# A change to a kernel

A Trainium2 kernel in Tile for eight cores. Each change is traced through the code before it is run; then its result is given, and at the end why.

## The inputs

From the reference program:

~~~python
kernel_name = 'mk_seq_postln_d2_jaxref_r8_2ad373'
~~~

The reference program's inputs, by name, type and shape, before any split over the cores:

~~~text
L0_attn_x: bfloat16 [1, 1024, 256]
L0_attn_Wq: bfloat16 [16, 256, 16]
L0_attn_bq: bfloat16 [16, 16]
L0_attn_Wk: bfloat16 [16, 256, 16]
L0_attn_bk: bfloat16 [16, 16]
L0_attn_Wv: bfloat16 [16, 256, 16]
L0_attn_bv: bfloat16 [16, 16]
L0_attn_Wo: bfloat16 [256, 256]
L0_attn_bo: bfloat16 [256]
L0_ffn_w_router: bfloat16 [8, 256]
L0_ffn_wg: bfloat16 [8, 128, 256]
L0_ffn_wu: bfloat16 [8, 128, 256]
L0_ffn_wd: bfloat16 [8, 256, 128]
L0_ffn_sw_gate: bfloat16 [512, 256]
L0_ffn_sw_up: bfloat16 [512, 256]
L0_ffn_sw_down: bfloat16 [256, 512]
L0_ffn_gate_w: bfloat16 [1, 256]
L1_attn_wq: bfloat16 [256, 256]
L1_attn_wk: bfloat16 [256, 256]
L1_attn_wv: bfloat16 [256, 256]
L1_attn_wo: bfloat16 [256, 256]
L1_ffn_Wg: bfloat16 [256, 4]
L1_ffn_bg: bfloat16 [4]
L1_ffn_W1: bfloat16 [4, 256, 1024]
L1_ffn_W2: bfloat16 [4, 1024, 256]
~~~

## The kernel

This version passes the check below. Parts that the changes do not touch are left out, as marked.

~~~python
import numpy as np
import concourse.bass as bass
from concourse import mybir
F32 = mybir.dt.float32
F16 = mybir.dt.float16
BF16 = mybir.dt.bfloat16
I32 = mybir.dt.int32
AF = mybir.ActivationFunctionType
OP = mybir.AluOpType
AX = mybir.AxisListType
CORES = ("core_a", "core_b", "hbm")
GROUPS = [list(range(8))]
# ... lines 13 to 29 left out
def kernel(tc, ins, outs):
    nc = tc.nc
    out = outs[0]
    V, A, G, PE, SP = nc.vector, nc.scalar, nc.gpsimd, nc.tensor, nc.sync
    rope_d = nc.inline_tensor(_rope_tables(), name="rope_tables")
    PSUM = bass.MemoryType.PSUM
    with (
        tc.tile_pool(name="consts", bufs=1) as cp,
        tc.tile_pool(name="work", bufs=1) as wp,
        tc.tile_pool(name="pt", bufs=3) as ptp,
        tc.tile_pool(name="ps_s", bufs=2, space=PSUM) as ps_s,
        tc.tile_pool(name="ps_acc", bufs=1, space=PSUM) as ps_acc,
        tc.tile_pool(name="ps_m", bufs=2, space=PSUM) as ps_m,
        tc.manual_schedule(engines={mybir.EngineType.PE, mybir.EngineType.Activation, mybir.EngineType.DVE, mybir.EngineType.SP}),
    ):
        x_sb = cp.tile([128, 8, 256], BF16, name="x_sb")
        xv = ins["L0_attn_x"][0].rearrange("(t p) c -> p t c", p=128)
        wqk = cp.tile([128, 8, 2, 16], BF16, name="wqk")
        wv0 = cp.tile([128, 2, 2, 16], BF16, name="wv0")
        bvb = cp.tile([128, 32], BF16, name="bvb")
        brow = cp.tile([128, 128], BF16, name="brow")
        SP.dma_start(out=x_sb[:, 0:4, :], in_=xv[:, 0:4, :])
        scratch = cp.tile([128, 512], BF16, name="scratch")
# ... lines 53 to 55 left out
        SP.dma_start(out=wqk[:, 0:4:2].rearrange("p h k d -> p h (k d)"), in_=ins["L0_attn_Wq"].rearrange("h (p k) d -> p h (k d)", p=128))
        SP.dma_start(out=wqk[:, 4:8:2].rearrange("p h k d -> p h (k d)"), in_=ins["L0_attn_Wk"].rearrange("h (p k) d -> p h (k d)", p=128))
        bcols = brow[0:1, :].rearrange("o (j h d) -> o j h d", j=2, h=2)
        SP.dma_start(out=bcols[:, 0, :, 0:16], in_=ins["L0_attn_bq"][:, :].rearrange("(o h) d -> o h d", o=1))
        SP.dma_start(out=bcols[:, 1, :, 0:16], in_=ins["L0_attn_bk"][:, :].rearrange("(o h) d -> o h d", o=1))
        SP.dma_start(out=x_sb[:, 4:8, :], in_=xv[:, 4:8, :])
        SP.dma_start(out=wv0[:].rearrange("p h k d -> p h (k d)"), in_=ins["L0_attn_Wv"].rearrange("h (p k) d -> p h (k d)", p=128))
        SP.dma_start(out=bvb[:], in_=ins["L0_attn_bv"][:, :].rearrange("h d -> (h d)").rearrange("(o f) -> o f", o=1).to_broadcast([128, 32]))
        ones_c = cp.tile([128, 1], BF16, name="ones_c")
        V.memset(ones_c[:], 1.0)
        warm = cp.tile([128, 1], F32, name="warm")
        A.activation(warm[:], scratch[:, 0:1], AF.Exp)
        qbd0 = cp.tile([128, 2, 1024], F16, name="qbd0")
        kT = cp.tile([128, 1024], F16, name="kT")
        V.memset(kT[:], 0.0)
        V.memset(qbd0[:], 0.0)
        idb = cp.tile([128, 128], BF16, name="idb")
        G.memset(idb[:], 1.0)
        G.affine_select(out=idb[:], in_=idb[:], pattern=[[-1, 128]], base=0, channel_multiplier=1, compare_op=OP.is_equal, fill=0.0)
        v0 = wp.tile([128, 8, 2, 17], F16, name="v0")
        G.memset(v0[:], 1.0)
        tri = cp.tile([128, 128], BF16, name="tri")
        G.memset(tri[:], 1.0)
        G.affine_select(out=tri[:], in_=tri[:], pattern=[[1, 128]], base=0, channel_multiplier=-1, compare_op=OP.is_ge, fill=0.0)
        idh = cp.tile([128, 128], F16, name="idh")
        G.tensor_copy(idh[:], idb[:])
        hm = cp.tile([128, 8, 128], F16, name="hm")
        G.memset(hm[:], 1.0)
        G.affine_select(out=hm[:], in_=hm[:], pattern=[[-16, 8], [0, 128]], base=0, channel_multiplier=1, compare_op=OP.is_ge, fill=0.0)
        G.affine_select(out=hm[:], in_=hm[:], pattern=[[16, 8], [0, 128]], base=15, channel_multiplier=-1, compare_op=OP.is_ge, fill=0.0)
        hmask = hm[:, :, 0]
        ones_r = cp.tile([1, 128], BF16, name="ones_r")
        G.memset(ones_r[:], 1.0)
        mhalf = cp.tile([128, 1], F32, name="mhalf")
        G.memset(mhalf[:], -0.5)
        idf = cp.tile([128, 128], F32, name="idf")
        G.tensor_copy(idf[:], idb[:])
        def pe_warm(n, cols, src=None):
            src = scratch if src is None else src
            ps = ps_s.tile([128, 2, 512], F32, tag="s", name="pwarm")
            for _ in range(n):
                PE.matmul(ps[:, 0, 0:cols], lhsT=src[:, 0:128], rhs=src[:, 0:cols], start=True, stop=True)
        pe_warm(5, 512)
        wg_n = cp.tile([128, 8, 256], BF16, name="wg_n")
        wu_n = cp.tile([128, 8, 256], BF16, name="wu_n")
        wd_n = cp.tile([128, 8, 2, 128], BF16, name="wd_n")
        sg_n = cp.tile([128, 4, 256], BF16, name="sg_n")
        su_n = cp.tile([128, 4, 256], BF16, name="su_n")
        sd_n = cp.tile([128, 2, 4, 128], BF16, name="sd_n")
        SP.dma_start(out=sg_n[:], in_=ins["L0_ffn_sw_gate"].rearrange("(b p) h -> p b h", p=128))
        SP.dma_start(out=su_n[:], in_=ins["L0_ffn_sw_up"].rearrange("(b p) h -> p b h", p=128))
        SP.dma_start(out=sd_n[:], in_=ins["L0_ffn_sw_down"].rearrange("(j p) (b i) -> p j b i", p=128, b=4))
        SP.dma_start(out=wg_n[:], in_=ins["L0_ffn_wg"].rearrange("e i h -> i e h"))
        SP.dma_start(out=wu_n[:], in_=ins["L0_ffn_wu"].rearrange("e i h -> i e h"))
        for e in range(0, 8, 4):
            SP.dma_start(out=wd_n[:, e:e + 4].rearrange("p e j i -> p (e j) i"), in_=ins["L0_ffn_wd"][e:e + 4].rearrange("e (j p) i -> p (e j) i", p=128))
        pid = SP.partition_id()
        x_own = cp.tile([128, 256], BF16, name="x_own")
        SP.dma_start(out=x_own[:], in_=ins["L0_attn_x"][0, bass.ds(pid * 128, 128), :])
        rope = cp.tile([128, 2, 128], F32, name="rope")
        SP.dma_start(out=rope[:], in_=rope_d[bass.ds(pid * 128, 128), :].rearrange("p (a t) -> p a t", a=2))
        wo0 = cp.tile([128, 2, 256], BF16, name="wo0")
        SP.dma_start(out=wo0[:], in_=ins["L0_attn_Wo"].rearrange("(k p) n -> p k n", p=128))
        bo = cp.tile([1, 256], BF16, name="bo")
        SP.dma_start(out=bo[:], in_=ins["L0_attn_bo"][:].rearrange("(o f) -> o f", o=1))
        router_n = cp.tile([9, 256], BF16, name="router_n")
        SP.dma_start(out=router_n[0:8, :], in_=ins["L0_ffn_w_router"][:, :])
        SP.dma_start(out=router_n[8:9, :], in_=ins["L0_ffn_gate_w"][:, :])
        l1n = {}
# ... lines 125 to 134 stand in the diff
            ps = ps_m.tile([128, len(blocks), 128], BF16, tag="m", name="tp")
            for i, b in enumerate(blocks):
                PE.transpose(ps[:, i, :], b, idb[:])
            copy(dst, ps[:])
        def vcopy(o, i):
            V.tensor_copy(o, i)
        def acopy(o, i):
            A.copy(o, i)
        def normalize(acc, dst, n):
            r = wp.tile([128, n], F32, name="rden", bufs=2)
            V.reciprocal(r[:], acc[:, :, 16])
            V.tensor_tensor(dst, acc[:, :, 0:16], r[:].unsqueeze(2).to_broadcast([128, n, 16]), op=OP.mult)
        def peaks(nq, nk, n):
            pn = ps_acc.tile([16, 2, 128], F32, tag="acc", name="pn")
            PE.matmul(pn[0:n, 0, :], lhsT=nq, rhs=idb[:], start=True, stop=True)
            PE.matmul(pn[0:n, 1, :], lhsT=nk, rhs=idb[:], start=True, stop=True)
            return pn
        def exceeds(pn, n, name):
            mx = wp.tile([16, 2], F32, name=name + "_mx")
            V.tensor_reduce(mx[0:n], pn[0:n], axis=AX.X, op=OP.max)
            big = wp.tile([16, 1], BF16, name=name + "_big")
            V.tensor_scalar(big[0:n], mx[0:n, 0:1], mx[0:n, 1:2], 16.0 * SAFE_SQ, op0=OP.mult, op1=OP.is_gt)
            pc = ps_acc.tile([1, 1], F32, tag="acc", name="pcnt")
            PE.matmul(pc[:], lhsT=big[0:n], rhs=ones_c[0:n, :], start=True, stop=True)
            fl = wp.tile([1, 1], I32, name=name)
            V.tensor_scalar(fl[:], pc[:], 0.5, None, op0=OP.is_gt)
            return fl
        def exact_head(scores, values, dst, mask):
            ps = ps_s.tile([128, 1024], F32, tag="s", name="x_ps")
            scores(ps)
            s = wp.tile([128, 1024], F32, name="x_s")
            if mask is None:
                V.tensor_copy(s[:], ps[:])
            else:
                V.tensor_tensor(s[:], ps[:], mask, op=OP.add)
            m = wp.tile([128, 1], F32, name="x_m")
            V.tensor_reduce(m[:], s[:], axis=AX.X, op=OP.max)
            V.tensor_scalar(m[:], m[:], -0.25, None, op0=OP.mult)
            p = wp.tile([128, 8, 128], BF16, name="x_p")
            A.activation(p[:].rearrange("p a b -> p (a b)"), s[:], AF.Exp, bias=m[:], scale=0.25)
            pT = wp.tile([128, 8, 128], BF16, name="x_pT")
            transpose_blocks([p[:, i, :] for i in range(8)], pT[:], vcopy)
            a = ps_m.tile([128, 1, 17], F32, tag="m", name="x_a")
            for i in range(8):
                PE.matmul(a[:, 0, :], lhsT=pT[:, i, :], rhs=values(i), start=i == 0, stop=i == 7)
            normalize(a[:], dst.unsqueeze(1), 1)
        bqk = cp.tile([128, 1], F32, name="bqk")
        wqc = cp.tile([128, 2, 8, 16], BF16, name="wqc")
        xT = wp.tile([128, 2, 1024], BF16, name="xT")
        def x_transposes(half):
            ps = []
            for k in range(2):
                p = ps_s.tile([128, 4, 128], BF16, tag="s", name="xtp") if half == 0 else ps_acc.tile([128, 4, 128], BF16, tag=("acc", "acc2")[k], name="xtp1")
                for t in range(4):
                    PE.transpose(p[:, t, :], x_sb[:, 4 * half + t, k:256:2], idb[:])
                ps.append(p)
            for k in range(2):
                (acopy if k else vcopy)(xT[:, k, 512 * half:512 * half + 512], ps[k][:].rearrange("p t c -> p (t c)"))
        def qk(c0, n):
            pq = ps_m.tile([128, n], F32, tag="m", name="pq")
# ... lines 195 to 197 left out
        def values(half):
            pv = ps_m.tile([128, 4, 2, 16], F32, tag="m", name="pv")
            for t in range(4):
                tok = slice(512 * half + 128 * t, 512 * half + 128 * t + 128)
                for k in range(2):
                    PE.matmul(pv[:, t], lhsT=xT[:, k, tok], rhs=wv0[:, :, k, :], start=k == 0, stop=k == 1)
            V.tensor_tensor(v0[:, 4 * half:4 * half + 4, :, 0:16], pv[:], bvb[:].rearrange("p (h d) -> p h d", h=2).unsqueeze(1).to_broadcast([128, 4, 2, 16]), op=OP.add)
        def put_k(c0, ps):
            V.tensor_scalar(kT[0:64, c0:c0 + ps.shape[1]], ps[64:128, :], bqk[64:128, :], None, op0=OP.add)
        def put_q(h, c0, ps, eng):
            r = slice(32 * h, 32 * h + 32)
            dst, src = qbd0[r, h, c0:c0 + ps.shape[1]], ps[r, :]
            if eng is A:
                A.activation(dst, src, AF.Identity, bias=bqk[r, :])
            else:
                V.tensor_scalar(dst, src, bqk[r, :], None, op0=OP.add)
        segs = [[(0, 0, 4)], [(1, 1, 3), (3, 3, 1)], [(2, 2, 2), (6, 6, 2)], [(5, 5, 3), (7, 7, 1)], [(4, 4, 4)], [(0, 4, 4)], [(1, 4, 4)], [(2, 4, 4)], [(3, 4, 4)]]
        acc0 = [ps_acc.tile([128, 4, 2, 17], F32, tag="acc", name="acc0a"), ps_acc.tile([128, 4, 2, 17], F32, tag="acc2", name="acc0b")]
# ... lines 216 to 218 left out
        def scores0(i):
            sts[i] = st = ps_s.tile([128, 2, 512], F32, tag="s", name="st")
            off = 0
            for kb, qb, n in segs[i]:
                for h in range(2):
                    PE.matmul(st[:, h, off:off + 128 * n], lhsT=kT[:, 128 * kb:128 * kb + 128], rhs=qbd0[:, h, 128 * qb:128 * (qb + n)], start=True, stop=True)
                off += 128 * n
        def exps0(i):
            pts[i] = pt = ptp.tile([128, 2, 4, 128], BF16, tag="pt", name="pt")
            A.activation(pt[:].rearrange("p h s q -> p h (s q)"), sts[i][:], AF.Exp, scale=0.25)
            slot = 0
            for kb, qb, n in segs[i]:
                if kb == qb:
                    V.tensor_tensor(pt[:, :, slot, :], pt[:, :, slot, :], tri[:].unsqueeze(1).to_broadcast([128, 2, 128]), op=OP.mult)
                slot += n
        def apply0(i):
            todo = []
            slot = 0
            for kb, qb, n in segs[i]:
                todo += [(kb == qb + j, slot + j, kb, qb + j) for j in range(n)]
                slot += n
            for _, sl, kb, qb in sorted(todo):
                g = qb // 4
                for h in range(2):
                    left[g] -= 1
                    PE.matmul(
                        acc0[g][:, qb % 4, h, :], lhsT=pts[i][:, h, sl, :], rhs=v0[:, kb, h, :],
                        start=seen[g], stop=left[g] == 0, skip_group_check=True,
# ... lines 247 to 255 left out
        jobs = [
# ... lines 257 to 260 left out
        for k in range(2):
            jobs.append(([wg_n[:, e, k * 128:(k + 1) * 128] for e in range(8)], wgT[:, k]))
        for k in range(2):
            jobs.append(([wu_n[:, e, k * 128:(k + 1) * 128] for e in range(8)], wuT[:, k]))
        for b in range(2):
            jobs.append(([wd_n[:, 4 * b + e, j, :] for e in range(4) for j in range(2)], wdT[:, 4 * b:4 * b + 4].rearrange("p e j i -> p (e j) i")))
        part = {}
        def half_job(i, p):
            blocks, dst = jobs[i]
            if p == 0:
                part[i] = ps_m.tile([128, 8, 128], BF16, tag="m", name="tp")
            for j in range(4 * p, 4 * p + 4):
                PE.transpose(part[i][:, j, :], blocks[j], idb[:])
# ... lines 274 to 279 stand in the diff
        V.tensor_copy(wqc[:].rearrange("p k j d -> p j k d"), wqk[:])
        V.tensor_copy(bqk[:], pb[:])
        pqa, pqb = qk(0, 256), qk(256, 256)
        put_k(0, pqa[:])
        put_q(0, 256, pqb[:], A)
        put_q(0, 0, pqa[:], V)
        put_q(1, 256, pqb[:], A)
        put_q(1, 0, pqa[:], V)
        A.activation(kT[0:64, 256:512], pqb[64:128, :], AF.Identity, bias=bqk[64:128, :])
        x_transposes(1)
        scores0(0)
        pqc = qk(512, 512)
        put_k(512, pqc[:])
        put_q(0, 512, pqc[:], V)
        exps0(0)
# ... lines 295 to 353 stand in the diff
            first = wp.tile([128, 8], F32, name="first")
            G.iota(first[:], pattern=[[128, 8]], base=0, channel_multiplier=0, allow_small_or_imprecise_dtypes=True)
            hide = wp.tile([128, 1024], F32, name="hide")
            with tc.For_i(0, 8, 1) as qb:
                V.tensor_scalar(hide[:], ahead[:], first[:, bass.ds(qb, 1)], -1.0e30, op0=OP.is_gt, op1=OP.mult)
                for h in range(2):
                    def scores(ps, h=h):
                        for c in range(2):
                            PE.matmul(ps[:, 512 * c:512 * c + 512], lhsT=qbd0[:, h, bass.ds(qb * 128, 128)], rhs=kT[:, 512 * c:512 * c + 512], start=True, stop=True)
                    exact_head(scores, lambda i, h=h: v0[:, i, h, :], y_mine[:].rearrange("p q f -> p (q f)")[:, bass.ds(qb * 32 + 16 * h, 16)], hide[:])
        A.activation(warm[:], mhalf[:], AF.Silu)
        y_all = wp.tile([128, 8, 32], F16, name="y_all")
        with tc.collective(replica_groups=GROUPS, shared_outs=[y_all[:]], sems=1) as cc:
# ... lines 367 to 381 stand in the diff
            SP.dma_start(out=w1[:, e], in_=ins["L1_ffn_W1"][e].rearrange("(k p) h -> p k h", p=128))
        for e in range(4):
            SP.dma_start(out=w2[:, e], in_=ins["L1_ffn_W2"][e].rearrange("(b p) d -> p b d", p=128))
        def to_T(src16, name):
            ps = ps_m.tile([128, 2, 128], F16, tag="m", name="xps")
            for k in range(2):
                PE.transpose(ps[:, k, :], src16[:, k * 128:(k + 1) * 128], idh[:])
            t = wp.tile([128, 2, 128], F16, name=name)
            V.tensor_copy(t[:], ps[:])
            return t
        def layer_norm(r, name, full=True):
# ... lines 393 to 398 left out
            V.tensor_scalar(ve[:], mv[:, 1:2], 1e-5, None, op0=OP.add)
            G.tensor_tensor(rstd[:], ve[:], mhalf[:], op=OP.pow)
            hi = wp.tile([128, 256], F16 if full else BF16, name=name + "h")
            V.tensor_scalar(hi[:], r, mv[:, 0:1], rstd[:], op0=OP.subtract, op1=OP.mult)
            if not full:
                return hi
            nmr = wp.tile([128, 1], F32, name="nmr")
            V.tensor_scalar(nmr[:], mv[:, 0:1], rstd[:], -1.0, op0=OP.mult, op1=OP.mult)
            xT = to_T(hi[:], name + "T")
            x32 = wp.tile([128, 256], F32, name=name)
            A.activation(x32[:], r, AF.Identity, bias=nmr[:], scale=rstd[:])
            lo = wp.tile([128, 256], F16, name=name + "l")
            V.tensor_tensor(lo[:], x32[:], hi[:], op=OP.subtract)
            return hi, x32, lo, xT
# ... lines 413 to 425 stand in the diff
            pg = ps_s.tile([128, 2, 4, 128], F32, tag="s", name="pg")
            gT, uT = (sgT, suT) if c == 0 else (wgT[:, :, 4 * c - 4:4 * c], wuT[:, :, 4 * c - 4:4 * c])
            for j, wT in ((0, gT), (1, uT)):
                for e in range(4):
                    for k in range(2):
                        PE.matmul(pg[:, j, e, :], lhsT=wT[:, k, e, :], rhs=x1T[:, k, :], start=k == 0, stop=k == 1)
            pgs.append(pg)
        sils, hus = [], []
        def silu_up(c):
            sil = wp.tile([128, 4, 128], F32, name="sil", bufs=2)
            sils.append(sil)
            A.activation(sil[:], pgs[c][:, 0], AF.Silu)
            hu = wp.tile([128, 4, 128], F32, name="hu", bufs=2)
            hus.append(hu)
            V.tensor_tensor(hu[:], pgs[c][:, 1], sil[:], op=OP.mult)
        pcs, hcs = [], []
        def spread(c):
            pc = ps_m.tile([128, 4, 128], F32, tag="m", name="pc")
            pcs.append(pc)
            for e in range(4 if c else 1):
                col = 4 * c - 4 + e if c else 8
                PE.matmul(pc[:, e, :], lhsT=comb[:, col:col + 1].to_broadcast([128, 128]), rhs=idh[:], start=True, stop=True)
        def combine(c):
            hc = wp.tile([128, 4, 128], F16, name="hc", bufs=2)
            hcs.append(hc)
            V.tensor_tensor(hc[:], hus[c][:], pcs[c][:] if c else pcs[c][:, 0:1, :].to_broadcast([128, 4, 128]), op=OP.mult)
# ... lines 452 to 455 left out
        acc_f = ps_acc.tile([128, 256], F32, tag="acc2", name="acc_f")
        gate_up(0)
        x1lT = to_T(x1l[:], "x1lT")
        lg = ps_m.tile([128, 9], F32, tag="m", name="lg")
        for i, (xt, k) in enumerate(((x1T, 0), (x1T, 1), (x1lT, 0), (x1lT, 1))):
            PE.matmul(lg[:], lhsT=xt[:, k, :], rhs=wrT[:, k, :], start=i == 0, stop=i == 3)
        top = wp.tile([128, 8], F32, name="top")
        V.max(top[:], lg[:, 0:8])
        nm = wp.tile([128, 1], F32, name="nm")
        V.tensor_scalar(nm[:], top[:, 0:1], top[:, 1:2], -0.5, op0=OP.add, op1=OP.mult)
        msk = wp.tile([128, 9], F32, name="msk")
        G.memset(msk[:, 8:9], 0.5)
# ... lines 468 to 497 stand in the diff
            G.memset(t[:], 0.0)
            for k in range(2):
# ... lines 500 to 506 stand in the diff
            for j, w in enumerate((l1T[n][:], l1T[n + "r"])):
                for k in range(2):
                    PE.matmul(pa[:, j, :], lhsT=w[:, k, 128 * g:128 * g + 128], rhs=x2T[:, k, :], start=k == 0, stop=k == 1)
            t1 = wp.tile([128, 2, 128], F32, name="rt1", bufs=2)
            V.tensor_tensor(t1[:], pa[:], rope[:], op=OP.mult)
            V.tensor_tensor(dst, t1[:, 0, :], t1[:, 1, :], op=OP.add)
        kR = wp.tile([128, 2, 128], F16, name="kR")
# ... lines 514 to 521 stand in the diff
        pvv = ps_s.tile([128, 256], F32, tag="s", name="pvv")
# ... lines 523 to 557 stand in the diff
            st = ps_s.tile([128, 8, 128], F32, tag="s", name="st1")
            for q in range(2):
                PE.matmul(
                    st[:, 4 * q:4 * q + 4, :].rearrange("p h q -> p (h q)"), lhsT=k_all[:, g, kb, :],
                    rhs=qbd[:, g, 4 * q:4 * q + 4, :].rearrange("p h q -> p (h q)"), start=True, stop=True,
                )
            pt1[i] = ptp.tile([128, 8, 128], BF16, tag="pt", name="pt1")
            A.activation(pt1[i][:], st[:], AF.Exp, scale=0.25)
        def apply1(i):
            g, kb = divmod(i, 8)
            for h in range(8):
                PE.matmul(
                    acc1[g][:, h, :], lhsT=pt1[i][:, h, :], rhs=v_all[:, g, kb, 17 * h:17 * h + 17],
                    start=kb == 0 and h == 0, stop=kb == 7 and h == 7, skip_group_check=True,
                )
            if kb == 7:
                normalize(acc1[g][:], y1[:, 128 * g:128 * g + 128].rearrange("p (h d) -> p h d", h=8), 8)
        scores1(0)
        scores1(1)
# ... lines 577 to 588 stand in the diff
                    def scores(ps, g=g):
                        for c in range(2):
                            PE.matmul(ps[:, 512 * c:512 * c + 512], lhsT=qbd[:, g].rearrange("p h q -> p (h q)")[:, bass.ds(h * 128, 128)], rhs=k_all[:, g, 4 * c:4 * c + 4, :].rearrange("p r t -> p (r t)"), start=True, stop=True)
                    exact_head(scores, lambda i, g=g: v_all[:, g, i, bass.ds(h * 17, 17)], y1[:, bass.ds(h * 16 + 128 * g, 16)], None)
        A.activation(warm[:], mhalf[:], AF.Gelu)
        po1 = ps_acc.tile([128, 256], F32, tag="acc", name="po1")
# ... lines 595 to 603 stand in the diff
        def expert_in(e):
            ph = ps_s.tile([128, 8, 128], F32, tag="s", name="ph")
            for b in range(8):
                for k in range(2):
                    PE.matmul(ph[:, b, :], lhsT=w1[:, e, k, 128 * b:128 * b + 128], rhs=x3T[:, k, :], start=k == 0, stop=k == 1)
            h1s[e] = wp.tile([128, 8, 128], F16, name="h1", bufs=2)
            A.activation(h1s[e][:], ph[:], AF.Gelu)
        ys = wp.tile([128, 4, 256], F16, name="ys")
        def expert_out(e):
# ... lines 613 to 653 stand in the diff
        expert_in(2)
        A.copy(ys[:, 0, :], acc_y[0][:, 0, :])
        expert_out(1)
        expert_in(3)
        A.copy(ys[:, 1, :], acc_y[0][:, 1, :])
# ... lines 659 to 687 stand in the diff
        with tc.collective(replica_groups=GROUPS, shared_outs=[fin_all[:]], sems=1) as cc:
            (recv,) = cc.sems
            inc = cc.remote_dma_broadcast_einops(fin_all[:], fin[:], remote_sem=recv, repeat="R p f -> S p R f")
            cc.wait_inc(recv, inc, acquire=[fin_all[:]])
        SP.dma_start(out=out[0].rearrange("(r p) f -> p r f", p=128), in_=fin_all[:])
~~~

## The check

Each version is built for the chip and then run in the instruction-level simulator with its race detector on. The run must end, and the outputs must be finite and agree with the reference within bounds. A version can fail by a data race, a semaphore race, a deadlock, NaN or inf, wrong values, a read of memory that it has not written, or a refusal by the build. The simulator fills memory that was never written with NaN and refuses most reads of bytes that still belong to an earlier tile. Tile gives a tile its slot at its first write; tiles of one tag take their slots in the order in which the code first writes them, while other ready work may be reordered; a deadlock over slots is found when the kernel is built.

## Change 1, to the kernel above

~~~diff
--- before.py
+++ after.py
@@ -125,10 +125,12 @@
         for n in ("wk", "wv", "wq", "wo"):
             l1n[n] = cp.tile([128, 2, 256], BF16, name=n + "_n")
             SP.dma_start(out=l1n[n][:], in_=ins["L1_attn_" + n].rearrange("(b p) c -> p b c", p=128))
-        wgr = cp.tile([128, 2, 4], BF16, name="wgr")
-        SP.dma_start(out=wgr[:], in_=ins["L1_ffn_Wg"].rearrange("(k p) e -> p k e", p=128))
-        bg = cp.tile([1, 4], BF16, name="bg")
-        SP.dma_start(out=bg[:], in_=ins["L1_ffn_bg"][:].rearrange("(o f) -> o f", o=1))
+        wgr = cp.tile([128, 2, 8], BF16, name="wgr")
+        G.memset(wgr[:], 0.0)
+        SP.dma_start(out=wgr[:, :, 0:4], in_=ins["L1_ffn_Wg"].rearrange("(k p) e -> p k e", p=128))
+        bg = cp.tile([1, 8], BF16, name="bg")
+        G.memset(bg[:], -3.0e38)
+        SP.dma_start(out=bg[:, 0:4], in_=ins["L1_ffn_bg"][:].rearrange("(o f) -> o f", o=1))
         w1 = cp.tile([128, 4, 2, 1024], BF16, name="w1")
         w2 = cp.tile([128, 4, 8, 256], BF16, name="w2")
         def transpose_blocks(blocks, dst, copy):
@@ -274,6 +276,12 @@
             if p:
                 V.tensor_copy(dst, part[i][:])
         y_mine = wp.tile([128, 8, 32], F16, name="y_mine")
+        sq = wp.tile([128, 3, 1024], BF16, name="sq")
+        srcs = (qbd0[:, 0, :], qbd0[:, 1, :], kT[:])
+        def square(half):
+            for i in range(3):
+                sl = slice(512 * half, 512 * half + 512)
+                G.tensor_tensor(sq[:, i, sl], srcs[i][:, sl], srcs[i][:, sl], op=OP.mult)
         x_transposes(0)
         pb = ps_m.tile([128, 1], F32, tag="m", name="pb")
         PE.matmul(pb[:], lhsT=brow[:], rhs=ones_c[:], start=True, stop=True)
@@ -295,59 +303,58 @@
         put_q(1, 512, pqc[:], A)
         scores0(1)
         exps0(1)
+        square(0)
         values(0)
         scores0(2)
         exps0(2)
+        square(1)
+        half_job(0, 0)
+        half_job(0, 1)
         apply0(0)
         values(1)
         scores0(3)
         exps0(3)
         apply0(1)
-        sq = wp.tile([128, 3, 1024], BF16, name="sq")
-        srcs = (qbd0[:, 0, :], qbd0[:, 1, :], kT[:])
-        def square(i):
-            G.tensor_tensor(sq[:, i, :], srcs[i], srcs[i], op=OP.mult)
         def norms0(ts):
             for t in ts:
                 tok = slice(128 * t, 128 * t + 128)
                 for h in range(2):
                     PE.matmul(pn0[:, t, h:h + 1], lhsT=sq[:, h, tok], rhs=ones_c[:], start=True, stop=True)
                 PE.matmul(pn0[:, t, 2:4], lhsT=sq[:, 2, tok], rhs=hm[:, 0:4:2, 0], start=True, stop=True)
-        for i in range(3):
-            square(i)
         scores0(4)
         exps0(4)
         apply0(2)
-        half_job(0, 0)
+        half_job(1, 0)
         scores0(5)
         exps0(5)
         apply0(3)
-        half_job(0, 1)
+        half_job(1, 1)
         normalize(acc0[0][:].rearrange("p q h d -> p (q h) d"), y_mine[:, 0:4].rearrange("p q (h d) -> p (q h) d", h=2), 8)
         pn0 = ps_acc.tile([128, 8, 4], F32, tag="acc", name="pn0")
         scores0(6)
         exps0(6)
         apply0(4)
-        half_job(1, 0)
+        half_job(2, 0)
         scores0(7)
         exps0(7)
+        norms0(range(0, 8))
         apply0(5)
-        half_job(1, 1)
+        half_job(2, 1)
+        nqk = wp.tile([128, 4], BF16, name="nqk")
+        V.tensor_reduce(nqk[:], pn0[:].rearrange("p t j -> p j t"), axis=AX.X, op=OP.max)
         scores0(8)
         exps0(8)
-        norms0(range(0, 8))
-        nqk = wp.tile([128, 4], BF16, name="nqk")
-        V.tensor_reduce(nqk[:], pn0[:].rearrange("p t j -> p j t"), axis=AX.X, op=OP.max)
+        pn = peaks(nqk[:, 0:2], nqk[:, 2:4], 2)
         apply0(6)
-        half_job(2, 0)
-        half_job(2, 1)
+        half_job(3, 0)
+        half_job(3, 1)
         apply0(7)
-        pn = peaks(nqk[:, 0:2], nqk[:, 2:4], 2)
-        half_job(3, 0)
+        flag0 = exceeds(pn, 2, "flag0")
+        po = ps_s.tile([128, 256], F32, tag="s", name="po")
+        PE.matmul(po[:], lhsT=ones_r[:], rhs=bo[:], start=True, stop=False)
+        PE.matmul(po[:], lhsT=idb[:], rhs=x_own[:], start=False, stop=False)
         apply0(8)
-        half_job(3, 1)
         normalize(acc0[1][:].rearrange("p q h d -> p (q h) d"), y_mine[:, 4:8].rearrange("p q (h d) -> p (q h) d", h=2), 8)
-        flag0 = exceeds(pn, 2, "flag0")
         with tc.If(nc.values_load(flag0[:], min_val=0, max_val=1) == 1):
             ahead = wp.tile([128, 1024], F32, name="ahead")
             G.iota(ahead[:], pattern=[[1, 1024]], base=0, channel_multiplier=-1, allow_small_or_imprecise_dtypes=True)
@@ -367,15 +374,12 @@
             (recv,) = cc.sems
             inc = cc.remote_dma_broadcast_einops(y_all[:], y_mine[:], remote_sem=recv, rearrange="R p S f -> S p R f")
             cc.wait_inc(recv, inc, acquire=[y_all[:]])
-        for blocks, dst, c in ((jobs[4] + (vcopy,)), (jobs[5] + (acopy,)), (jobs[6] + (vcopy,))):
-            transpose_blocks(blocks, dst, c)
         psr = ps_m.tile([128, 2, 10], BF16, tag="m", name="psr")
         for k in range(2):
             PE.transpose(psr[:, k, 0:9], router_n[:, k * 128:(k + 1) * 128], idb[0:9, 0:9])
         A.copy(wrT[:], psr[:, :, 0:9])
-        po = ps_acc.tile([128, 256], F32, tag="acc", name="po")
-        PE.matmul(po[:], lhsT=ones_r[:], rhs=bo[:], start=True, stop=False)
-        PE.matmul(po[:], lhsT=idb[:], rhs=x_own[:], start=False, stop=False)
+        transpose_blocks(*jobs[4], vcopy)
+        transpose_blocks(*jobs[5], acopy)
         G.tensor_copy(w1[0:1, :, 0, 0:1], y_all[0:1, 0:1, 0:1].to_broadcast([1, 4, 1]))
         G.tensor_copy(w2[0:1, :, 0, 0:1], y_all[0:1, 0:1, 0:1].to_broadcast([1, 4, 1]))
         for e in range(4):
@@ -413,13 +417,12 @@
         y0T = to_T(y_all[:].rearrange("p r f -> p (r f)"), "y0T")
         for k in range(2):
             PE.matmul(po[:], lhsT=y0T[:, k, :], rhs=wo0[:, k, :], start=False, stop=k == 1)
-        transpose_blocks(*jobs[7], acopy)
-        transpose_blocks(*jobs[8], acopy)
+        transpose_blocks(*jobs[6], acopy)
         l1T = {}
-        def l1_transpose(n):
+        def l1_transpose(n, copy=acopy):
             l1T[n] = wp.tile([128, 2, 256], BF16, name=n + "T")
-            transpose_blocks([l1n[n][:, b, k * 128:(k + 1) * 128] for k in range(2) for b in range(2)], l1T[n][:].rearrange("p k (b i) -> p k b i", b=2).rearrange("p k b i -> p (k b) i"), acopy)
-        pe_warm(6, 128)
+            transpose_blocks([l1n[n][:, b, k * 128:(k + 1) * 128] for k in range(2) for b in range(2)], l1T[n][:].rearrange("p k (b i) -> p k b i", b=2).rearrange("p k b i -> p (k b) i"), copy)
+        pe_warm(10, 128)
         x1h, x1, x1l, x1T = layer_norm(po[:], "x1")
         pgs = []
         def gate_up(c):
@@ -468,30 +471,31 @@
         V.tensor_scalar(msk[:, 0:8], lg[:, 0:8], top[:, 1:2], 0.5, op0=OP.is_ge, op1=OP.mult)
         gate_up(1)
         silu_up(0)
-        l1_transpose("wk")
         th = wp.tile([128, 9], F32, name="th")
         A.activation(th[:, 0:8], lg[:, 0:8], AF.Tanh, bias=nm[:])
         A.activation(th[:, 8:9], lg[:, 8:9], AF.Tanh, scale=0.5)
         comb = wp.tile([128, 9], F16, name="comb")
         V.scalar_tensor_tensor(comb[:], th[:], 1.0, msk[:], op0=OP.add, op1=OP.mult)
+        spread(0)
         PE.matmul(acc_f[:], lhsT=idh[:], rhs=x1h[:], start=True, stop=False)
         PE.matmul(acc_f[:], lhsT=idh[:], rhs=x1l[:], start=False, stop=False)
-        spread(0)
         combine(0)
+        silu_up(1)
         gate_up(2)
-        silu_up(1)
-        l1_transpose("wq")
         spread(1)
         combine(1)
+        transpose_blocks(*jobs[7], acopy)
+        silu_up(2)
         down(0)
-        silu_up(2)
+        transpose_blocks(*jobs[8], acopy)
         spread(2)
         combine(2)
         down(1)
-        for n in ("wv", "wo"):
-            l1_transpose(n)
+        l1_transpose("wk")
+        l1_transpose("wq")
         A.activation(warm[:], sils[-1][:, 0, 0:1], AF.Exp)
         down(2)
+        l1_transpose("wv")
         for n in ("wk", "wq"):
             t = wp.tile([128, 2, 16, 16], BF16, name=n + "R")
             src = l1T[n][:].rearrange("p k (h d) -> p k h d", d=16)
@@ -500,7 +504,7 @@
                 G.tensor_scalar(t[:, k, :, 0:4], src[:, k, :, 4:8], -1.0, None, op0=OP.mult)
                 G.tensor_copy(t[:, k, :, 4:8], src[:, k, :, 0:4])
             l1T[n + "r"] = t[:].rearrange("p k h d -> p k (h d)")
-        pe_warm(16, 128)
+        pe_warm(14, 128)
         x2h, x2, x2l, x2T = layer_norm(acc_f[:], "x2")
         def rope_T(n, dst, g):
             pa = ps_m.tile([128, 2, 128], F32, tag="m", name="pa")
@@ -514,8 +518,8 @@
         qR = wp.tile([128, 2, 128], F16, name="qR")
         sq1 = wp.tile([128, 2, 2, 128], BF16, name="sq1")
         k_all = wp.tile([128, 2, 8, 128], F16, name="k_all")
-        v_all = wp.tile([128, 2, 8, 144], F16, name="v_all")
-        v1 = wp.tile([128, 2, 144], F16, name="v1")
+        v_all = wp.tile([128, 2, 8, 136], F16, name="v_all")
+        v1 = wp.tile([128, 2, 136], F16, name="v1")
         qbd = wp.tile([128, 2, 8, 128], F16, name="qbd")
         G.memset(v1[:], 1.0)
         rope_T("wk", kR[:, 0, :], 0)
@@ -523,35 +527,37 @@
         for k in range(2):
             PE.matmul(pvv[:], lhsT=x2T[:, k, :], rhs=l1T["wv"][:, k, :], start=k == 0, stop=k == 1)
         for g in range(2):
-            A.copy(v1[:, g, 0:136].rearrange("p (h d) -> p h d", h=8)[:, :, 0:16], pvv[:, 128 * g:128 * g + 128].rearrange("p (h d) -> p h d", h=8))
+            A.copy(v1[:, g, :].rearrange("p (h d) -> p h d", h=8)[:, :, 0:16], pvv[:, 128 * g:128 * g + 128].rearrange("p (h d) -> p h d", h=8))
         rope_T("wk", kR[:, 1, :], 1)
-        V.tensor_tensor(sq1[:, 0], kR[:], kR[:], op=OP.mult)
-        pkn = ps_m.tile([128, 2, 8], F32, tag="m", name="pkn")
-        for g in range(2):
-            PE.matmul(pkn[:, g, :], lhsT=sq1[:, 0, g, :], rhs=hmask, start=True, stop=True)
-        V.tensor_scalar(v1[:, :, 136:144], pkn[:], 60000.0, None, op0=OP.min)
-        with tc.collective(replica_groups=GROUPS, shared_outs=[k_all[:], v_all[:]], sems=4) as cc:
+        kn_own = wp.tile([128, 16], F16, name="kn_own")
+        kn_all = wp.tile([128, 8, 16], F16, name="kn_all")
+        def add_norms(j, src):
+            pkn = ps_m.tile([128, 2, 8], F32, tag="m", name="pkn")
+            V.tensor_tensor(sq1[:, j], src[:], src[:], op=OP.mult)
+            for g in range(2):
+                PE.matmul(pkn[:, g, :], lhsT=sq1[:, j, g, :], rhs=hmask, start=True, stop=True)
+            return pkn[:].rearrange("p g h -> p (g h)")
+        def q_side(g):
+            rope_T("wq", qR[:, g, :], g)
+            V.tensor_tensor(qbd[:, g], qR[:, g:g + 1, :].to_broadcast([128, 8, 128]), hm[:], op=OP.mult)
+        q_side(0)
+        V.tensor_scalar(kn_own[:], add_norms(0, kR), 60000.0, None, op0=OP.min)
+        with tc.collective(replica_groups=GROUPS, shared_outs=[k_all[:], v_all[:], kn_all[:]], sems=5) as cc:
             s = cc.sems
             incs = []
             for g in range(2):
                 incs.append(cc.remote_dma_broadcast_einops(k_all[:, g], kR[:, g, :], remote_sem=s[2 * g], repeat="R p f -> S p R f"))
                 incs.append(cc.remote_dma_broadcast_einops(v_all[:, g], v1[:, g, :], remote_sem=s[2 * g + 1], repeat="R p f -> S p R f"))
+            incs.append(cc.remote_dma_broadcast_einops(kn_all[:], kn_own[:], remote_sem=s[4], repeat="R p f -> S p R f"))
             for g in range(2):
                 cc.wait_inc(s[2 * g], incs[2 * g], acquire=[k_all[:, g]])
                 cc.wait_inc(s[2 * g + 1], incs[2 * g + 1], acquire=[v_all[:, g]])
-        for g in range(2):
-            rope_T("wq", qR[:, g, :], g)
-            V.tensor_tensor(qbd[:, g], qR[:, g:g + 1, :].to_broadcast([128, 8, 128]), hm[:], op=OP.mult)
-        V.tensor_tensor(sq1[:, 1], qR[:], qR[:], op=OP.mult)
-        pqn = ps_m.tile([128, 2, 8], F32, tag="m", name="pqn")
-        for g in range(2):
-            PE.matmul(pqn[:, g, :], lhsT=sq1[:, 1, g, :], rhs=hmask, start=True, stop=True)
+            cc.wait_inc(s[4], incs[4], acquire=[kn_all[:]])
         qn = wp.tile([128, 16], BF16, name="qn")
-        V.tensor_copy(qn[:], pqn[:].rearrange("p g h -> p (g h)"))
-        pe_warm(20, 128)
+        pe_warm(12, 128)
         y1 = wp.tile([128, 256], F16, name="y1")
         acc1 = [ps_acc.tile([128, 8, 17], F32, tag="acc", name="acc1a"), ps_acc.tile([128, 8, 17], F32, tag="acc2", name="acc1b")]
-        kn = wp.tile([128, 2, 8], BF16, name="kn")
+        kn = wp.tile([128, 16], BF16, name="kn")
         pt1 = {}
         def scores1(i):
             g, kb = divmod(i, 8)
@@ -577,12 +583,20 @@
         for i in range(16):
             if i + 2 < 16:
                 scores1(i + 2)
+            if i == 15:
+                pe_warm(8, 128)
             apply1(i)
+            if i == 1:
+                q_side(1)
+            if i == 3:
+                V.tensor_copy(qn[:], add_norms(1, qR))
+                l1_transpose("wo", vcopy)
             if i == 9:
-                V.tensor_reduce(kn[:], v_all[:, :, :, 136:144].rearrange("p g r h -> p g h r"), axis=AX.X, op=OP.max)
-                pn1 = peaks(qn[:], kn[:].rearrange("p g h -> p (g h)"), 16)
+                V.tensor_reduce(kn[:], kn_all[:].rearrange("p r h -> p h r"), axis=AX.X, op=OP.max)
+                pn1 = peaks(qn[:], kn[:], 16)
             if i == 11:
                 flag1 = exceeds(pn1, 16, "flag1")
+        pe_warm(6, 128)
         with tc.If(nc.values_load(flag1[:], min_val=0, max_val=1) == 1):
             with tc.For_i(0, 8, 1) as h:
                 for g in range(2):
@@ -595,9 +609,10 @@
         PE.matmul(po1[:], lhsT=idh[:], rhs=x2h[:], start=True, stop=False)
         PE.matmul(po1[:], lhsT=idh[:], rhs=x2l[:], start=False, stop=False)
         y1T = to_T(y1[:], "y1T")
+        pe_warm(6, 128)
         for k in range(2):
             PE.matmul(po1[:], lhsT=y1T[:, k, :], rhs=l1T["wo"][:, k, :], start=False, stop=k == 1)
-        pe_warm(16, 128)
+        pe_warm(20, 128)
         x3h, x3, x3l, x3T = layer_norm(po1[:], "x3")
         acc_y = [ps_acc.tile([128, 2, 256], F32, tag="acc", name="acc_y0"), ps_acc.tile([128, 2, 256], F32, tag="acc2", name="acc_y1")]
         phs, h1s = {}, {}
@@ -613,41 +628,36 @@
             for b in range(8):
                 PE.matmul(acc_y[e // 2][:, e % 2, :], lhsT=h1s[e][:, b, :], rhs=w2[:, e, b, :], start=b == 0, stop=b == 7)
         x3lT = to_T(x3l[:], "x3lT")
-        lg1 = ps_m.tile([128, 4], F32, tag="m", name="lg1")
+        lg1 = ps_m.tile([128, 8], F32, tag="m", name="lg1")
         for i, (xt, k) in enumerate(((x3T, 0), (x3T, 1), (x3lT, 0), (x3lT, 1))):
             PE.matmul(lg1[:], lhsT=xt[:, k, :], rhs=wgr[:, k, :], start=i == 0, stop=False)
         PE.matmul(lg1[:], lhsT=ones_r[:], rhs=bg[:], start=False, stop=True)
         expert_in(0)
-        l8 = wp.tile([128, 8], F32, name="l8")
-        G.memset(l8[:, 4:8], -3.0e38)
-        V.tensor_copy(l8[:, 0:4], lg1[:])
         top1 = wp.tile([128, 8], F32, name="top1")
-        V.max(top1[:], l8[:])
+        V.max(top1[:], lg1[:])
         nm1 = wp.tile([128, 1], F32, name="nm1")
         V.tensor_scalar(nm1[:], top1[:, 0:1], top1[:, 1:2], -0.5, op0=OP.add, op1=OP.mult)
-        asg = wp.tile([128, 4], F32, name="asg")
-        V.tensor_scalar(asg[:], l8[:, 0:4], top1[:, 1:2], None, op0=OP.is_ge)
-        dd = wp.tile([128, 4], F32, name="dd")
-        V.tensor_scalar(dd[:], l8[:, 0:4], nm1[:], None, op0=OP.add)
         pen = wp.tile([128, 4], F32, name="pen")
-        V.tensor_scalar(pen[:], asg[:], 1.0e30, -1.0e30, op0=OP.mult, op1=OP.add)
+        V.tensor_scalar(pen[:], lg1[:, 0:4], top1[:, 1:2], -1.0e30, op0=OP.is_lt, op1=OP.mult)
         key = wp.tile([128, 4], F32, name="key")
-        V.tensor_tensor(key[:], dd[:], pen[:], op=OP.add)
+        V.scalar_tensor_tensor(key[:], lg1[:, 0:4], nm1[:], pen[:], op0=OP.add, op1=OP.add)
         key_all = wp.tile([128, 8, 4], F32, name="key_all")
         with tc.collective(replica_groups=GROUPS, shared_outs=[key_all[:]], sems=1) as cc:
             (recv,) = cc.sems
             inc = cc.remote_dma_broadcast_einops(key_all[:], key[:], remote_sem=recv, repeat="R p f -> S p R f")
             cc.wait_inc(recv, inc, acquire=[key_all[:]])
-        th1 = wp.tile([128, 4], F32, name="th1")
-        A.activation(th1[:], dd[:], AF.Tanh)
         kb_src = wp.tile([128, 4, 128], F32, name="kb_src")
         V.tensor_copy(kb_src[:], key[:].unsqueeze(2).to_broadcast([128, 4, 128]))
-        pw = wp.tile([128, 4], F32, name="pw")
-        V.tensor_scalar(pw[:], th1[:], 0.5, 0.5, op0=OP.mult, op1=OP.add)
-        expert_in(1)
+        th1 = wp.tile([128, 4], F32, name="th1")
+        A.activation(th1[:], lg1[:, 0:4], AF.Tanh, bias=nm1[:])
+        asg = wp.tile([128, 4], F32, name="asg")
+        V.tensor_scalar(asg[:], lg1[:, 0:4], top1[:, 1:2], 0.5, op0=OP.is_ge, op1=OP.mult)
+        pa = wp.tile([128, 4], F32, name="pa_w")
+        V.scalar_tensor_tensor(pa[:], th1[:], 1.0, asg[:], op0=OP.add, op1=OP.mult)
         pkb = ps_m.tile([128, 4, 128], F32, tag="m", name="pkb")
         for e in range(4):
             PE.transpose(pkb[:, e, :], kb_src[:, e, :], idf[:])
+        expert_in(1)
         own = wp.tile([128, 4, 128], F32, name="own")
         V.tensor_copy(own[:], pkb[:])
         expert_out(0)
@@ -659,29 +669,28 @@
         expert_out(2)
         A.copy(ys[:, 2, :], acc_y[1][:, 0, :])
         cmp = wp.tile([128, 8, 4, 128], BF16, name="cmp")
-        def compare(eng, r0, r1):
-            eng.tensor_tensor(
-                cmp[:, r0:r1], key_all[:, r0:r1, :].unsqueeze(3).to_broadcast([128, r1 - r0, 4, 128]),
-                own[:].unsqueeze(1).to_broadcast([128, r1 - r0, 4, 128]), op=OP.is_gt,
+        cnt = ps_m.tile([128, 4], F32, tag="m", name="cnt")
+        for r in range(0, 8, 2):
+            V.tensor_tensor(
+                cmp[:, r:r + 2], key_all[:, r:r + 2, :].unsqueeze(3).to_broadcast([128, 2, 4, 128]),
+                own[:].unsqueeze(1).to_broadcast([128, 2, 4, 128]), op=OP.is_gt,
             )
-        for r in range(0, 8, 2):
-            compare(V, r, r + 2)
-        cnt = ps_m.tile([128, 4], F32, tag="m", name="cnt")
+        def count(rs):
+            for r in rs:
+                for e in range(4):
+                    PE.matmul(cnt[:, e:e + 1], lhsT=cmp[:, r, e, :], rhs=ones_c[:], start=r == 0 and e == 0, stop=r == 7 and e == 3, skip_group_check=True)
+        count(range(0, 4))
         expert_out(3)
         A.copy(ys[:, 3, :], acc_y[1][:, 1, :])
         pr = ps_s.tile([128, 256], F32, tag="s", name="pr")
         PE.matmul(pr[:], lhsT=idh[:], rhs=x3h[:], start=True, stop=False)
         PE.matmul(pr[:], lhsT=idh[:], rhs=x3l[:], start=False, stop=False)
+        count(range(4, 8))
+        gate = wp.tile([128, 4], F32, name="gate")
+        V.scalar_tensor_tensor(gate[:], cnt[:], 255.5, pa[:], op0=OP.is_lt, op1=OP.mult)
+        dg = wp.tile([128, 4, 128], F16, name="dg")
         for e in range(4):
-            for r in range(8):
-                PE.matmul(cnt[:, e:e + 1], lhsT=cmp[:, r, e, :], rhs=ones_c[:], start=r == 0, stop=r == 7)
-        sel = wp.tile([128, 4], F32, name="sel")
-        V.scalar_tensor_tensor(sel[:], cnt[:], 255.5, asg[:], op0=OP.is_lt, op1=OP.mult)
-        gate = wp.tile([128, 4], F32, name="gate")
-        V.tensor_tensor(gate[:], sel[:], pw[:], op=OP.mult)
-        dg = wp.tile([128, 4, 128], F16, name="dg")
-        V.tensor_tensor(dg[:], idh[:].unsqueeze(1).to_broadcast([128, 4, 128]), gate[:].unsqueeze(2).to_broadcast([128, 4, 128]), op=OP.mult)
-        for e in range(4):
+            V.tensor_scalar(dg[:, e, :], idh[:], gate[:, e:e + 1], None, op0=OP.mult)
             PE.matmul(pr[:], lhsT=dg[:, e, :], rhs=ys[:, e, :], start=False, stop=e == 3)
         fin = layer_norm(pr[:], "fin", False)
         fin_all = wp.tile([128, 8, 256], BF16, name="fin_all")
~~~

### Trace

1. The hunks in order.
 - wgr becomes [128,2,8] and bg [1,8], each with a Pool memset before a partial DMA.
 - sq, srcs and `square(half)` move up.
 - Layer 0: half_jobs shift, norms0/nqk/peaks/exceeds come earlier, and po moves from tag "acc" to tag "s", before the If.
 - Jobs 4 to 8 are respread and `l1_transpose` gains a copy argument.
 - The FFN order changes.
 - v1/v_all shrink to 136, with new kn_own/kn_all and sems=5.
 - q_side(1), the q norms and "wo" move into the apply1 loop, and more pe_warm calls are added.
 - Layer 1 router: l8, dd, sel and pw go; cnt becomes one accumulation group; dg is built per expert.

2. PSUM budget. Tag "s" has 2 slots of 4 KiB (4 banks), acc and acc2 one bank each, tag "m" 2 banks: 8 in all. po at 1 KiB fits an "s" slot, so the total stays 8.

3. Is sq ready, and read from written bytes? `square(0)` reads columns 0:512 of qbd0 and kT, after the puts of pqa and pqb. `square(1)` reads 512:1024, after `put_k(512, ...)` and both `put_q(.., 512, ..)`. Rows the puts skip hold zeros from `V.memset(kT[:], 0.0)` and `V.memset(qbd0[:], 0.0)`. norms0 follows in program order, so Tile's tracked dependency covers Pool to PE.

4. Tag "acc" in layer 0. Group 0 (query blocks 0 to 3) gets its last contribution in apply0(2): segs[2] holds (2,2,2), and segs[3] has only query blocks 5 to 7. `normalize(acc0[0]...)` comes after apply0(3), then pn0. norms0 on PE waits for that Vector read; Vector's earlier work needs only earlier PE work. nqk reads pn0 before `pn = peaks(...)`; mx reads pn before pc is written; fl reads pc. Applies 5 to 8 write acc0[1] in acc2. No cycle forms.

5. Tags "pt" and "m" there. pt has 3 slots: exps0(5) needs apply0(2), and exps0(8) needs apply0(5), both issued earlier. half_job(0) takes an "m" slot once pqc is consumed, and its copy precedes the add of values(1) on Vector. `jobs = [` has four unseen lines; the names used downstream fit three entries there, which makes jobs 3 and 4 wg, 5 and 6 wu, 7 and 8 wd.

6. Can po, held in an "s" slot across the If, starve others? scores0(8) and exps0(8) precede it, so st(7) is read and its slot is free. Inside the If, each trip writes x_ps for h=0 and then h=1, with one slot remaining. The second waits for `V.tensor_tensor(s[:], ps[:], mask, op=OP.add)` of the first, and that Vector read depends on nothing later. Slots come from a free pool, so po's slot is not demanded. pe_warm(10) then uses the other slot; pg(0) follows it on PE; pg(1) waits for the last layer_norm read of po on Scalar or Vector, which is issued before; pg(2) waits for silu_up(0). Satisfied.

7. Does the open group of po lose its bits? The Trainium skill's PSUM page says `first_mm` clears only its own bank over the written quadrants. x_ps, pe_warm and the transposes are in other slots, hence other banks. The y0T matmuls with start=False still add.

8. Weight transposes. Job 6 (wuT, k=1) precedes gate_up(1). Job 7 fills wdT[:, 0:4] before down(0) and job 8 fills 4:8 before down(1); down's body is unseen, but either pairing of down(1), down(2) with those halves finds them written. sgT, suT and sdT come from half_jobs 0 to 2.

9. FFN slots. pc(0) is freed by combine(0), pc(1) by combine(1). tp7 takes pc(0)'s slot and tp8 pc(1)'s or tp7's, and pc(2) follows. hc has 2 bufs: combine(2) waits for down(0), already issued on PE. sil and hu of chunk 2 reuse chunk 0, whose sil is read by the multiply in silu_up(0) and whose hu by combine(0). All the waits point backwards.

10. v1 and v_all: 8*17 = 136, so `17 * h:17 * h + 17` ends at 136 and the rearrange divides evenly. No reader of 136:144 remains: kn now reduces kn_all, [128,8,16] viewed as p h r, giving 16 maxima. `pn1 = peaks(qn[:], kn[:], 16)` has matching shapes. kn_all is waited by `cc.wait_inc(s[4], incs[4], acquire=[kn_all[:]])`, on its own semaphore; the five sems map 0 to 3 for k and v, 4 for the norms.

11. Loop trips. q_side(0) fills qbd[:,0] before scores1(0). At i=1 q_side(1) fills qbd[:,1]; scores1(8) is issued at i=6. At i=3 both halves of qR exist, so `add_norms(1, qR)` and qn are complete; at i=9 qn is read, after normalize(acc1[0]) at i=7 freed "acc". At i=15 the last st1 was issued at i=13, so pwarm waits only on issued Exps. l1T["wo"] is written at i=3, before po1 uses it; l1T["wv"] precedes pvv; wk and wq precede their rotated copies.

12. Router padding. Pool's memset then SP's DMA overlap on wgr and bg; Tile orders them. Every column 4:8 of lg1 is 0 + 1*(-3.0e38), finite in bf16 and fp32. `V.max(top1[:], lg1[:])` gets 8 columns; top-2 come from the four real ones.

13. Arithmetic. pen = (lg < top1)*-1e30 equals the old asg*1e30-1e30. key = (lg+nm1)+pen as before. pa = (tanh+1)*(asg*0.5) equals asg*pw. gate = (cnt<255.5)*pa equals sel*pw. Each Vector instruction has one PSUM tensor input; the skill's limit is one.

14. Slots near lg1: lg1 stays until asg; pkb takes the slot x3lT released; cnt then takes lg1's or pkb's. th1 on Scalar and asg on Vector read one bank, and Tile serializes same-bank pairs of different engines.

15. Is cnt right with a single start? r=0, e=0 clears the bank's bits and writes column 0. r=0, e=1 to 3 find clear bits and overwrite. r=1, e=0 adds; r=7, e=3 ends. `count(range(4, 8))` resumes after expert_out(3) and pr, which sit in other banks. So each column holds eight sums.

16. dg: each `V.tensor_scalar(dg[:, e, :], ...)` precedes its matmul into pr, stop at e==3. gate[:, e:e+1] is a legal fp32 [128,1] scalar. Space: kn_all adds 256 B while v_all loses 256 B, and the other growth is tens of bytes.

17. Weighing: no fault was found. The riskiest new access is po held in an "s" slot across the If, closed by the Vector read of x_ps that frees the other slot; next is cnt's single start, closed by the cleared bits. The expectation is a pass.

Verdict before the run: it passes the check (chance of passing: 84 in 100).

### Result

The version deadlocked.

~~~text
concourse.bass_interp.DeadlockException: Deadlock detected!
Tile x_ps_544 (needed by I-525, BassTileConditionalBlock from kernel.py::358) is waiting for a slot of tag 's' of pool 'ps_s' (bufs=2); only 1 of that tag's slots is held (by po_497), but this control-flow block can't start until as many are free as its body uses.
If the tiles on a line above must be live at the same time, raise bufs= for their tag or give some of them another tag.
Core 0, ins I-610, InstActivation from kernel.py::371 deadlocked waiting for instruction I-525, BassTileConditionalBlock from kernel.py::358 to start in instruction I-610
Core 0, ins I-615, InstRemoteDMABroadcastHostgenTriggerAnt from kernel.py::375 deadlocked waiting for instruction I-609, InstTensorTensor from kernel.py::148 to complete in instruction I-615
Core 0, ins I-615, InstRemoteDMABroadcastHostgenTriggerAnt from kernel.py::375 deadlocked waiting for instruction I-576, InstTensorTensor from kernel.py::148 to complete in instruction I-615
Core 0, ins I-616, InstRemoteWaitInc from kernel.py::376 deadlocked waiting for instruction I-615, InstRemoteDMABroadcastHostgenTriggerAnt from kernel.py::375 to complete in instruction I-616
Core 0, ins I-618, InstMatmult from kernel.py::379 deadlocked waiting for instruction I-525, BassTileConditionalBlock from kernel.py::358 to start in instruction I-618
Core 0, ins I-618, InstMatmult from kernel.py::379 deadlocked waiting for instruction I-599, InstMatmult from kernel.py::181 to start in instruction I-618
Core 0, ins I-619, InstMatmult from kernel.py::379 deadlocked waiting for instruction I-618, InstMatmult from kernel.py::379 to start in instruction I-619
Core 0, ins I-619, InstMatmult from kernel.py::379 deadlocked waiting for instruction I-599, InstMatmult from kernel.py::181 to start in instruction I-619
Core 0, ins I-620, InstTensorCopy from kernel.py::380 deadlocked waiting for instruction I-619, InstMatmult from kernel.py::379 to complete in instruction I-620
[cut]
~~~

## Trying a fix

The first line of the message says that `x_ps_544`, in block I-525 (kernel.py::358, the `tc.If` on `flag0`), needs tag "s", bufs=2, while `po_497` holds one slot. The block starts only when as many slots are free as its body uses. `exact_head` is traced for h=0 and h=1, so the body takes two `x_ps` tiles, hence both slots. The change moved `po` from tag "acc" after the If to tag "s" before it; its last reader is `layer_norm(po[:], "x1")`, behind the If. The slot is never released. This repair keeps `po` early but outside tags "s" and "m", both used by the body. Tag "acc" fits: `exceeds` has read `pcnt`, `acc0[1]` is in "acc2", and the body uses neither tag. The If on `flag1` has no such "s" tile across it.

~~~diff
--- before.py
+++ after.py
@@ -351,5 +351,5 @@
         apply0(7)
         flag0 = exceeds(pn, 2, "flag0")
-        po = ps_s.tile([128, 256], F32, tag="s", name="po")
+        po = ps_acc.tile([128, 256], F32, tag="acc", name="po")
         PE.matmul(po[:], lhsT=ones_r[:], rhs=bo[:], start=True, stop=False)
         PE.matmul(po[:], lhsT=idb[:], rhs=x_own[:], start=False, stop=False)
~~~

Both "s" slots become free once the last `st` and its Exp are done, so I-525 can start. `po` takes 1 KiB in the one existing "acc" bank and adds no space. Its first write waits for the Vector read of `pcnt`, which needs only earlier PE work; the next "acc" tile is `acc1a`, after the x1 layer norm. The remaining risk is a second fault that the build stop hid in layer 1 or the router. Chance of passing: 89 in 100.

The patched version passed the check.

The run confirms that moving `po` to tag "acc" lets the block start, and the check finds no second fault; the patched version was not run on a chip. The patch cures the fault for the check and keeps the bias and residual matmuls before the `tc.If`. It gives up only the place in tag "s": those matmuls now wait for Vector's read of `pcnt`. No other place needs mending.

## Why change 1 failed

The deciding rule comes from the message: for a tag of which its body's tiles hold no slot yet, as tag "s" here, a control-flow block starts only when as many slots are free as its body uses, so a tile like `po`, which the body does not use and which is released only behind the block, counts against it for the whole wait. Before the change `po` was created after the `tc.If` and under tag "acc"; no "s" slot was held by it when the block had to start.

On a chip. The build stops while the instructions are being ordered, so no program exists and nothing reaches a chip.

The trace in hindsight. Step 6 went wrong. It asked the right question about `po` across the If, then answered "The second waits for `V.tensor_tensor(s[:], ps[:], mask, op=OP.add)` of the first". That treats the block's tiles as taking slots one by one, as straight-line code does, and "Slots come from a free pool, so po's slot is not demanded" is false here: the body uses both slots of the tag, so the block cannot start while `po` holds one. The block asks for its slots before it starts, so the order of reads inside it does not help.

Step 17 named the right access and closed it with that false reason. Step 2 counted bytes and banks correctly, but not which slots are held when the block starts. The patched version leaves the block as it is and passes, so the place of `po` alone decided the case.

To carry over. When a change makes a tile that the block's body does not use live across a `tc.If`, count the slots of its tag that the block's body uses and compare with the slots left free when the block must start. That number is at most the tag's `bufs=`: the body here writes four tiles of tag "m", which has two slots, and the patched version passes. While fewer slots of the tag are free than that number, as here with two `x_ps` tiles and one free slot of two, reuse of a slot by successive tiles of the body cannot be relied on.
